# Rescheduling the next batch's QK projection and the V evacuation inside the attention step of a fused attention and FFN kernel

A Trainium2 kernel in raw Bass, reviewed for correctness before it was run.

## The reference

~~~python
import numpy as np
import jax
import jax.numpy as jnp
def _softmax(x, axis=-1):
    return jax.nn.softmax(x, axis=axis)
def _gelu(x):
    return jax.nn.gelu(x, approximate=True)
def _silu(x):
    return jax.nn.silu(x)
def _sigmoid(x):
    return jax.nn.sigmoid(x)
def _layernorm(x, axis=-1, eps=1e-05):
    m = jnp.mean(x, axis=axis, keepdims=True)
    v = jnp.var(x, axis=axis, keepdims=True)
    return (x - m) / jnp.sqrt(v + eps)
def _scatter_add(tgt, idx, src, axis=0):
    return tgt.at[idx].add(src)
def _segment_sum(src, seg, n):
    return jax.ops.segment_sum(src, seg, n)
kernel_name = 'mk_prb_d1_jaxref_r8_66ae17'
def setup_inputs(seed: int=0):
    np.random.seed(seed)
    _w = jnp.asarray
    def _L0_attn_setup():
        import jax, jax.numpy as jnp
        import numpy as np
        HIDDEN = 256
        HEADS = 16
        HEAD_DIM = HIDDEN // HEADS
        NEG = -10000000000.0
        key = jax.random.key(seed)
        k1, k2, k3 = jax.random.split(key, 3)
        x = jax.random.normal(k1, (2, 256, HIDDEN), dtype=jnp.float32)
        w_qkv = jax.random.normal(k2, (HIDDEN, 3 * HIDDEN), dtype=jnp.float32) / np.sqrt(HIDDEN)
        w_out = jax.random.normal(k3, (HIDDEN, HIDDEN), dtype=jnp.float32) / np.sqrt(HIDDEN)
        return {'x': x, 'w_qkv': w_qkv, 'w_out': w_out}
    _L0_attn_in = _L0_attn_setup()
    def _L0_ffn_setup():
        import jax, jax.numpy as jnp
        import numpy as np
        BF16 = jnp.bfloat16
        E4M3 = jnp.float8_e4m3fn
        FEATURES = 256
        HIDDEN = 1024
        B, S = (4, 256)
        def _qdot(x, w, out_dtype=BF16):
            return jnp.dot(x.astype(E4M3), w.astype(E4M3), preferred_element_type=out_dtype)
        key = jax.random.key(seed)
        k1, k2, k3 = jax.random.split(key, 3)
        x = jax.random.normal(k1, (B, S, FEATURES), dtype=BF16)
        w_gating = jax.random.normal(k2, (2, FEATURES, HIDDEN), dtype=jnp.float32) / np.sqrt(FEATURES)
        w_linear = jax.random.normal(k3, (HIDDEN, FEATURES), dtype=jnp.float32) / np.sqrt(HIDDEN)
        return {'x': x, 'w_gating': w_gating, 'w_linear': w_linear}
    _L0_ffn_in = _L0_ffn_setup()
    _d = {'L0_attn_x': _L0_attn_in['x'], 'L0_attn_w_qkv': _L0_attn_in['w_qkv'], 'L0_attn_w_out': _L0_attn_in['w_out'], 'L0_ffn_w_gating': _L0_ffn_in['w_gating'], 'L0_ffn_w_linear': _L0_ffn_in['w_linear']}
    _x0 = _d['L0_attn_x']
    _d['L0_attn_x'] = jax.random.normal(jax.random.fold_in(jax.random.key(seed), 1), (16, 256, 256), dtype=_x0.dtype)
    del _x0
    return _d
def reference(L0_attn_x, L0_attn_w_qkv, L0_attn_w_out, L0_ffn_w_gating, L0_ffn_w_linear):
    def _L0_attn_ref(x, w_qkv, w_out):
        import jax, jax.numpy as jnp
        import numpy as np
        HIDDEN = 256
        HEADS = 16
        HEAD_DIM = HIDDEN // HEADS
        NEG = -10000000000.0
        b, s, _ = x.shape
        qkv = x @ w_qkv
        qkv = qkv.reshape(b, s, 3, HEADS, HEAD_DIM)
        q, k, v = (qkv[:, :, 0], qkv[:, :, 1], qkv[:, :, 2])
        scale = jnp.sqrt(jnp.float32(HEAD_DIM)).astype(x.dtype)
        q = q / scale
        scores = jnp.einsum('bqhd,bkhd->bhqk', q, k)
        causal_mask = jnp.arange(s)[:, None] >= jnp.arange(s)[None, :]
        scores = jnp.where(causal_mask[None, None], scores, NEG)
        attn = jax.nn.softmax(scores, axis=-1)
        out = jnp.einsum('bhqk,bkhd->bqhd', attn, v).reshape(b, s, HIDDEN)
        return out @ w_out
    def _L0_ffn_ref(x, w_gating, w_linear):
        import jax, jax.numpy as jnp
        import numpy as np
        BF16 = jnp.bfloat16
        E4M3 = jnp.float8_e4m3fn
        FEATURES = 256
        HIDDEN = 1024
        B, S = (4, 256)
        def _qdot(x, w, out_dtype=BF16):
            return jnp.dot(x.astype(E4M3), w.astype(E4M3), preferred_element_type=out_dtype)
        ff_gate = _qdot(x, w_gating[0])
        gate_value = jax.nn.gelu(ff_gate)
        ff1 = _qdot(x, w_gating[1])
        activations = gate_value * ff1
        outputs = _qdot(activations, w_linear)
        return outputs
    x = L0_attn_x
    xn = _layernorm(x, axis=-1)
    x = x + _L0_attn_ref(xn, L0_attn_w_qkv, L0_attn_w_out) + _L0_ffn_ref(xn, L0_ffn_w_gating, L0_ffn_w_linear)
    return x
_drawn_inputs = setup_inputs
def setup_inputs(seed=0):
    import zlib
    import numpy as np
    out = dict(_drawn_inputs(seed))
    spreads = {}
    factors = {}
    for name, (base, spread) in spreads.items():
        noise = np.random.default_rng([zlib.crc32(name.encode()), seed]).standard_normal(out[name].shape)
        drawn = base * np.exp(spread * noise) if base else spread * noise
        out[name] = jnp.asarray(drawn.astype(out[name].dtype))
    for name, factor in factors.items():
        out[name] = (out[name] * factor).astype(out[name].dtype)
    return out
~~~

## The kernel before

This version passed the check below.

~~~python
from contextlib import ExitStack
import concourse.bass as bass
from concourse import mybir
F32 = mybir.dt.float32
F32R = mybir.dt.float32r
BF16 = mybir.dt.bfloat16
FP8 = mybir.dt.float8e4
ALU = mybir.AluOpType
ACT = mybir.ActivationFunctionType
AXIS_X = mybir.AxisListType.X
P = 128
EPS = 1e-5
MASKED = -1e30
def attention_ffn(nc, x, w_qkv, w_out, w_gating, w_linear, out):
    B, S, D = x.shape
    H = 16
    DH = D // H
    HID = w_linear.shape[0]
    KD = D // P
    TILES = B * S // P
    CT = 4
    C = CT * P
    CHUNKS = TILES // CT
    J = HID // P
    QT = S // P
    HG = 4
    G = H // HG
    N = 3 * G
    HALF = H // 2
    ROWS = 96
    Q_SCALE = DH ** -0.5
    QLO, QHI, KHI, KLO = range(4)
    x_tiles = x.rearrange("b (t p) d -> p (b t) d", p=P)
    out_tiles = out.rearrange("b (t p) d -> b p t d", p=P)
    xt_store = nc.dram_tensor("xt_store", (B, P, 2 * KD, S), F32, kind="Internal").ap()
    qk_store = nc.dram_tensor("qk_store", (2, 2, P, 4, S), F32, kind="Internal").ap()
    ctx = ExitStack()
    with ctx:
        def sb(name, shape, dt):
            return ctx.enter_context(nc.sbuf_tensor(name, shape, dt))
        def sem(name):
            return ctx.enter_context(nc.semaphore(name))
        xres = sb("xres", [P, TILES, D], F32)
        stack = [sb(f"stack{i}", [P, H, 2, S], F32R) for i in range(2)]
        arena = sb("arena", [P, G, N // G * 512], F32)
        wg_raw = arena[:, :, :].rearrange("p a b -> p (a b)")[:, 0:2 * KD * HID].rearrange("p (g k n) -> p g k n", g=2, k=KD)
        wl_raw = arena[:, :, :].rearrange("p a b -> p (a b)")[:, 2 * KD * HID:2 * KD * HID + J * D].rearrange("p (j n) -> p j n", j=J)
        w_raw = sb("w_raw", [P, KD, 4 * D], F32)
        wq_part = sb("wq_part", [P, 2, KD, 4 * D], F32R)
        wg8 = sb("wg8", [P, 2, KD, HID], FP8)
        wl8 = sb("wl8", [P, J, D], FP8)
        xn = sb("xn", [P, CT, D], F32)
        xt_part = sb("xt_part", [P, 2, KD, C], F32R)
        x8 = sb("x8", [P, KD, C], FP8)
        gate = sb("gate", [P, 2, C], BF16)
        act8 = sb("act8", [P, J, C], FP8)
        ffn = sb("ffn", [P, 2, 2, D], BF16)
        stats = sb("stats", [P, CT, 6], F32)
        mean_var = sb("mean_var", [P, CT, 2], F32)
        var_eps = sb("var_eps", [P, CT], F32)
        rstd = sb("rstd", [P, CT], F32)
        minus_half = sb("minus_half", [P, CT], F32)
        ident = sb("ident", [P, P], F32)
        causal = sb("causal", [P, QT, P], BF16)
        masked = sb("masked", [P, 3, 512], BF16)
        xs = [sb(f"xs{i}", [P, 2, KD, S], F32R) for i in range(2)]
        qk_part = sb("qk_part", [P, 2, 4, S], F32R)
        v_aug = [sb(f"v_aug{i}", [P, QT, H, 2 * DH], F32) for i in range(2)]
        row_max = sb("row_max", [P, QT, H], F32)
        neg_max = sb("neg_max", [H, S], F32R)
        o_raw = w_raw[:, 1, :].rearrange("p (g s) -> p g s", g=G)
        y = [w_raw[:, 0, i * QT * D:(i + 1) * QT * D].rearrange("p (t d) -> p t d", t=QT) for i in range(2)]
        r_den = sb("r_den", [P, QT, H], F32)
        o_norm = sb("o_norm", [P, QT, D], F32)
        ot_part = sb("ot_part", [P, 2, KD, S], F32R)
        bank = [ctx.enter_context(nc.psum_tensor(f"bank{i}", [P, 512], F32)) for i in range(6)]
        misc = ctx.enter_context(nc.psum_tensor("misc", [P, 2, 512], F32))
        gate_ps, up_ps, xt_ps, down_ps = bank[0:2], bank[2:4], bank[4:6], [misc[:, 0, :], misc[:, 1, :]]
        max_ps, exp_ps, pv_ps = bank[0:3], bank[3:5], bank[5]
        x_in = [sem(f"x_in{i}") for i in range(4)]
        wg_in = [sem(f"wg_in{i}") for i in range(2)]
        wl_in, wq_in = sem("wl_in"), sem("wq_in")
        wg_cast = sem("wg_cast")
        wl_cast, wq_scaled, wq_hi_done, wq_split = sem("wl_cast"), sem("wq_scaled"), sem("wq_hi_done"), sem("wq_split")
        const_step, consts = sem("const_step"), sem("consts")
        stats_step, stats_done, eps_added, rstd_done, xn_done = sem("stats_step"), sem("stats_done"), sem("eps_added"), sem("rstd_done"), sem("xn_done")
        xt_ready, xt_hi, x8_done, xt_lo, xt_stored = sem("xt_ready"), sem("xt_hi"), sem("x8_done"), sem("xt_lo"), sem("xt_stored")
        gate_ready, up_ready, gelu_done, act_done = sem("gate_ready"), sem("up_ready"), sem("gelu_done"), sem("act_done")
        down_ready, ffn_done, residual_done = sem("down_ready"), sem("ffn_done"), sem("residual_done")
        xs_in = [sem(f"xs_in{i}") for i in range(2)]
        qk_ready, qk_hi, qk_lo = sem("qk_ready"), sem("qk_hi"), sem("qk_lo")
        v_ready, v_done = sem("v_ready"), sem("v_done")
        qk_stored = [sem(f"qk_stored{i}") for i in range(2)]
        stacked = [sem(f"stacked{i}") for i in range(2)]
        max_ready, max_done = sem("max_ready"), sem("max_done")
        maxt_ready, neg_done, neg_in = sem("maxt_ready"), sem("neg_done"), sem("neg_in")
        exp_ready, exp_done, p_masked = sem("exp_ready"), sem("exp_done"), sem("p_masked")
        pv_ready, o_raw_done = sem("pv_ready"), sem("o_raw_done")
        o_ready, den_done, o_norm_done = sem("o_ready"), sem("den_done"), sem("o_norm_done")
        ot_ready, ot_hi, ot_lo = sem("ot_ready"), sem("ot_hi"), sem("ot_lo")
        y_ready, y_done = sem("y_ready"), sem("y_done")
        y_stored = [sem(f"y_stored{i}") for i in range(2)]
        block = ctx.enter_context(nc.Block())
        def ffn_steps(eng, step, project):
            step(0, True, True)
            with eng.Fori(1, CHUNKS - 2) as c:
                step(c, True, True)
            step(CHUNKS - 2, True, False)
            project()
            step(CHUNKS - 1, False, False)
        def at(c, n):
            return isinstance(c, int) and c == n
        def attention_steps(eng, step):
            step(0, 0)
            step(1, 1)
            with eng.Fori(1, B // 2 - 1) as pair:
                step(2 * pair, 2)
                step(2 * pair + 1, 3)
            for b in range(B - 2, B + 2):
                step(b, b)
        def has_max(k):
            return k < B
        def has_exp(k):
            return 1 <= k <= B
        def has_out(k):
            return 2 <= k <= B + 1
        def has_qk(k):
            return k + 2 < B
        def has_v(k):
            return k + 1 < B
        def settled(eng):
            eng.nop(nofuse=True)
        def load_xs(eng, b, k):
            src = xt_store[b] if isinstance(b, int) else xt_store[bass.ds(b, 1)].rearrange("b p k s -> (b p) k s")
            eng.dma_start(xs[k % 2][:, :, :, :].rearrange("p a k s -> p (a k) s").bitcast(F32), src).then_inc(xs_in[k % 2], 16)
        @block.sync
        def _(sp):
            def load_x(c, n, done):
                sp.dma_start(xres[:, c * CT:(c + n) * CT, :], x_tiles[:, c * CT:(c + n) * CT, :]).then_inc(done, 16)
            load_x(0, 1, x_in[0])
            for i in range(2):
                sp.dma_start(wg_raw[:, i], w_gating[i].rearrange("(k p) n -> p k n", p=P)).then_inc(wg_in[i], 16)
            load_x(1, 1, x_in[1])
            sp.dma_start(wl_raw, w_linear.rearrange("(j p) n -> p j n", p=P)).then_inc(wl_in, 16)
            load_x(2, 1, x_in[2])
            load_x(3, CHUNKS - 3, x_in[3])
            sp.dma_start(w_raw[:, :, 0:3 * D], w_qkv.rearrange("(k p) n -> p k n", p=P)).then_inc(wq_in, 16)
            sp.dma_start(w_raw[:, :, 3 * D:4 * D], w_out.rearrange("(k p) n -> p k n", p=P)).then_inc(wq_in, 16)
            def store_xt(c):
                sp.wait_ge(xt_lo, KD * (c + 1))
                for i in range(C // S):
                    sp.dma_start(xt_store[bass.ds(c * (C // S) + i, 1)].rearrange("b p k s -> (b p) k s"),
                                 xt_part[:, :, :, i * S:(i + 1) * S].rearrange("p a k s -> p (a k) s").bitcast(F32)
                                 ).then_inc(xt_stored, 16)
            with sp.Fori(0, CHUNKS - 2) as c:
                store_xt(c)
            def store_qk(b, k, u):
                sp.wait_ge(qk_lo, 2 * b + u + 1)
                sp.dma_start(qk_store[k % 2, u], qk_part[:, u, :, :].bitcast(F32)).then_inc(qk_stored[u], 16)
            def fill_stack(b, k, u):
                sp.wait_ge(qk_stored[u], 16 * (b + 1))
                settled(sp)
                if k < 2:
                    sp.wait_ge(consts, 2 + k)
                if k >= 2:
                    sp.wait_ge(exp_ready, N * (b - 2) + N // 2 * (u + 1))
                src = qk_store[k % 2, u].rearrange("(h d) s n -> d h s n", d=DH)
                dst = stack[k % 2][:, HALF * u:HALF * (u + 1), :, :].bitcast(F32)
                sp.dma_start(dst[0:DH], src[:, :, QHI:KLO, :]).then_inc(stacked[u], 16)
                for row, which, part in ((DH, 0, QLO), (DH, 1, KHI), (64, 0, QHI), (64, 1, KLO)):
                    sp.dma_start(dst[row:row + DH, :, which, :], src[:, :, part, :]).then_inc(stacked[u], 16)
            sp.wait_ge(xt_stored, 16 * (B - 4))
            load_xs(sp, 0, 0)
            load_xs(sp, 1, 1)
            store_xt(CHUNKS - 2)
            store_xt(CHUNKS - 1)
            for b in range(2):
                for u in range(2):
                    store_qk(b, b, u)
                if b == 0:
                    fill_stack(0, 0, 0)
                    fill_stack(0, 0, 1)
            def step(b, k):
                if k + 1 < B:
                    fill_stack(b + 1, k + 1, 0)
                if has_qk(k):
                    store_qk(b + 2, k + 2, 0)
                if has_out(k):
                    sp.wait_ge(y_done, b - 1)
                    sp.dma_start(out_tiles[b - 2] if isinstance(b, int) else
                                 out_tiles[bass.ds(b - 2, 1)].rearrange("b p t d -> (b p) t d"),
                                 y[k % 2][:, :, :]).then_inc(y_stored[k % 2], 16)
                if has_max(k):
                    sp.wait_ge(neg_done, b + 1)
                    sp.dma_start(stack[k % 2][ROWS:ROWS + 1, :, 0, :].bitcast(F32),
                                 neg_max[:, :].bitcast(F32)).then_inc(neg_in, 16)
                if k + 1 < B:
                    fill_stack(b + 1, k + 1, 1)
                if has_qk(k):
                    store_qk(b + 2, k + 2, 1)
            attention_steps(sp, step)
            for i in range(2):
                sp.wait_ge(y_stored[i], 16 * (B // 2))
        @block.gpsimd
        def _(pool):
            chain = [0]
            def link(ins):
                chain[0] += 1
                ins.then_inc(const_step, 1)
                pool.wait_ge(const_step, chain[0])
            nc.gpsimd.memset(minus_half[:], -0.5)
            nc.gpsimd.memset(ident[:], 0.0)
            link(nc.gpsimd.memset(causal[:], 0.0))
            link(nc.gpsimd.affine_select(ident[:], ident[:], pattern=[[1, P]], compare_op=ALU.not_equal, fill=1.0,
                                         base=0, channel_multiplier=-1))
            nc.gpsimd.affine_select(causal[:, 1, :], causal[:, 1, :], pattern=[[-1, P]], compare_op=ALU.is_ge,
                                    fill=MASKED, base=0, channel_multiplier=1).then_inc(consts, 1)
            def find_rstd(c):
                pool.wait_ge(stats_done, c + 1)
                settled(pool)
                nc.gpsimd.tensor_scalar(var_eps[:], mean_var[:, :, 1], EPS, None, ALU.add).then_inc(eps_added, 1)
                pool.wait_ge(eps_added, c + 1)
                nc.gpsimd.tensor_tensor(rstd[:], var_eps[:], minus_half[:], ALU.pow).then_inc(rstd_done, 1)
            def fill_constants(i):
                link(nc.gpsimd.memset(stack[i][ROWS:ROWS + 1, :, 1, :].bitcast(F32), 1.0))
                nc.gpsimd.memset(v_aug[i][:, :, :, :], 1.0).then_inc(consts, 1)
            find_rstd(0)
            link(nc.gpsimd.memset(stack[0][0:ROWS].bitcast(F32), 0.0))
            find_rstd(1)
            pool.wait_ge(wq_in, 32)
            nc.gpsimd.tensor_scalar(w_raw[:, :, 0:D], w_raw[:, :, 0:D], Q_SCALE, None, ALU.mult).then_inc(wq_scaled, 1)
            def step(c, has_next, has_stats):
                if has_stats:
                    find_rstd(c + 2)
                if at(c, 0):
                    pool.wait_ge(rstd_done, 3)
                    fill_constants(0)
                for i in range(2):
                    pool.wait_ge(ffn_done, 2 * c + i + 1)
                    t = c * CT + 2 * i
                    nc.gpsimd.tensor_tensor(xres[:, bass.ds(t, 2), :], xres[:, bass.ds(t, 2), :], ffn[:, i],
                                            ALU.add).then_inc(residual_done, 1)
            def second_stack():
                link(nc.gpsimd.memset(stack[1][0:ROWS].bitcast(F32), 0.0))
                fill_constants(1)
            ffn_steps(pool, step, second_stack)
            def mask_step(b, k):
                for g in range(G if has_exp(k) else 0):
                    for half, cols, width in ((0, 0, 2 * P), (1, HG * 2 * P, P)):
                        pool.wait_ge(exp_done, N * (b - 1) + 3 * g + 2 + half)
                        settled(pool)
                        diag = arena[:, g, cols:cols + HG * width].rearrange("p (h q) -> p h q", h=HG)[:, :, 0:P]
                        nc.gpsimd.affine_select(diag, diag, pattern=[[0, HG], [1, P]], compare_op=ALU.is_ge, fill=0.0,
                                                base=0, channel_multiplier=-1).then_inc(p_masked, 1)
            attention_steps(pool, mask_step)
        @block.vector
        def _(dve):
            def tile(c, i):
                return xres[:, bass.ds(c * CT + i, 1), :].rearrange("p a d -> p (a d)")
            def find_stats(c, i):
                if i == 0 and isinstance(c, int):
                    dve.wait_ge(x_in[min(c, 3)], 16)
                if i == 0 and not isinstance(c, int):
                    dve.wait_ge(x_in[3], 16)
                ins = nc.vector.bn_stats(stats[:, i, :], tile(c, i))
                if i == CT - 1:
                    ins.then_inc(stats_step, 1)
            def aggregate(c):
                dve.wait_ge(stats_step, c + 1)
                settled(dve)
                for i in range(CT):
                    last = nc.vector.bn_aggr(mean_var[:, i, :], stats[:, i, :])
                last.then_inc(stats_done, 1)
            def normalize(c, i):
                if i == 0:
                    dve.wait_ge(rstd_done, c + 1)
                    if not at(c, 0):
                        dve.wait_ge(xt_ready, KD * c)
                ins = nc.vector.tensor_scalar(xn[:, i, :], tile(c, i), mean_var[:, i, 0:1], rstd[:, i:i + 1],
                                              ALU.subtract, ALU.mult)
                if i == CT - 1:
                    ins.then_inc(xn_done, 1)
            def split_xt(c):
                for k in range(KD):
                    dve.wait_ge(x8_done, KD * c + k + 1)
                    nc.vector.tensor_tensor(xt_part[:, 1, k, :], xt_ps[k][:], xt_part[:, 0, k, :].bitcast(F32),
                                            ALU.subtract).then_inc(xt_lo, 1)
            for i in range(CT):
                find_stats(0, i)
            aggregate(0)
            for i in range(CT):
                normalize(0, i)
            dve.wait_ge(wg_in[1], 16)
            nc.vector.tensor_copy(wg8[:, 1], wg_raw[:, 1], saturate=False).then_inc(wg_cast, 1)
            for i in range(CT):
                find_stats(1, i)
            aggregate(1)
            split_xt(0)
            def step(c, has_next, has_stats):
                if at(c, CHUNKS - 2):
                    dve.wait_ge(wq_hi_done, 1)
                    nc.vector.tensor_tensor(wq_part[:, 1], w_raw[:, :, :], wq_part[:, 0].bitcast(F32),
                                            ALU.subtract).then_inc(wq_split, 1)
                for j in range(J):
                    dve.wait_ge(gelu_done, J * c + j + 1)
                    dve.wait_ge(up_ready, J * c + j + 1)
                    settled(dve)
                    nc.vector.tensor_tensor(act8[:, j, :], up_ps[j % 2][:], gate[:, j % 2, :], ALU.mult, saturate=False).then_inc(act_done, 1)
                    if has_next and j < CT:
                        normalize(c + 1, j)
                    if has_stats and j >= CT:
                        find_stats(c + 2, j - CT)
                if at(c, 0):
                    dve.wait_ge(wl_in, 16)
                    nc.vector.tensor_copy(wl8[:], wl_raw, saturate=False).then_inc(wl_cast, 1)
                if has_next:
                    split_xt(c + 1)
                if has_stats:
                    aggregate(c + 2)
            def split_qk(b, u):
                dve.wait_ge(qk_hi, 2 * b + u + 1)
                nc.vector.tensor_tensor(qk_part[:, u, QLO:KLO + 1:3, :], misc[:, 1 - u, :].rearrange("p (a s) -> p a s", a=2),
                                        qk_part[:, u, QHI:KLO, :].bitcast(F32), ALU.subtract).then_inc(qk_lo, 1)
            def first_batches():
                for b in range(2):
                    for u in range(2):
                        split_qk(b, u)
            ffn_steps(dve, step, first_batches)
            def attend(b, k):
                def find_max(n):
                    g, j = n // 3, n % 3
                    dve.wait_ge(max_ready, N * b + n + 1)
                    if n == 0 and k >= 1:
                        dve.wait_ge(maxt_ready, b)
                    settled(dve)
                    heads = HG if j == 0 else HG // 2
                    h = HG * g + (j - 1) * (HG // 2) if j else HG * g
                    qt, width = min(j, 1), 512 // heads
                    for i in range(heads):
                        last = nc.vector.tensor_tensor_reduce(
                            masked[:, n % 3, i * width:(i + 1) * width], max_ps[n % 3][:, i * width:(i + 1) * width],
                            causal[:, 1 - qt:2, :].rearrange("p a k -> p (a k)"), 1.0, -3e38,
                            ALU.add, ALU.max, row_max[:, qt, h + i:h + i + 1])
                    last.then_inc(max_done, 1)
                for n in range(N):
                    if has_max(k):
                        find_max(n)
                    if n == 2 and has_out(k):
                        o_ps = misc[:, :, :].rearrange("p t (h e) -> p t h e", h=H)
                        dve.wait_ge(o_ready, b - 1)
                        nc.vector.reciprocal(r_den[:], o_ps[:, :, :, DH]).then_inc(den_done, 1)
                        dve.wait_ge(den_done, b - 1)
                        nc.vector.tensor_tensor(o_norm[:, :, :].rearrange("p t (h d) -> p (t h) d", h=H),
                                                misc[:, :, :].rearrange("p t (h e) -> p (t h) e", h=H)[:, :, 0:DH],
                                                r_den[:, :, :].rearrange("p t h -> p (t h)").unsqueeze(2).broadcast_to([P, QT * H, DH]),
                                                ALU.mult).then_inc(o_norm_done, 1)
                    if n == 7 and has_qk(k):
                        split_qk(b + 2, 0)
                    if n == 6 and has_out(k):
                        dve.wait_ge(ot_hi, b - 1)
                        nc.vector.tensor_tensor(ot_part[:, 1], misc[:, 0, :].rearrange("p (c s) -> p c s", c=KD),
                                                ot_part[:, 0].bitcast(F32), ALU.subtract).then_inc(ot_lo, 1)
                    if n == 9 and has_out(k):
                        dve.wait_ge(y_ready, b - 1)
                        if k >= 4:
                            dve.wait_ge(y_stored[k % 2], 8 * (b - 2 - k % 2))
                        nc.vector.tensor_tensor(y[k % 2][:, :, :], misc[:, 1, :].rearrange("p (t d) -> p t d", t=QT),
                                                xres[:, bass.ds((b - 2) * QT, QT), :], ALU.add).then_inc(y_done, 1)
                if has_max(k):
                    dve.wait_ge(maxt_ready, b + 1)
                    if k >= 1:
                        dve.wait_ge(neg_in, 16 * b)
                    nc.vector.tensor_scalar(neg_max[:, :], misc[0:H, 1, 0:S], -1.0, None, ALU.mult).then_inc(neg_done, 1)
                if has_qk(k):
                    split_qk(b + 2, 1)
            attention_steps(dve, attend)
        @block.scalar
        def _(act):
            act.wait_ge(wg_in[0], 16)
            nc.scalar.copy(wg8[:, 0], wg_raw[:, 0], saturate=False).then_inc(wg_cast, 1)
            def evacuate_xt(c):
                for k in range(KD):
                    act.wait_ge(xt_ready, KD * c + k + 1)
                    if k == 0 and not (isinstance(c, int) and c == 0):
                        act.wait_ge(xt_stored, 16 * (C // S) * c)
                    nc.scalar.copy(xt_part[:, 0, k, :], xt_ps[k][:]).then_inc(xt_hi, 1)
                    nc.scalar.copy(x8[:, k, :], xt_ps[k][:], saturate=False).then_inc(x8_done, 1)
            evacuate_xt(0)
            def step(c, has_next, has_stats):
                if at(c, CHUNKS - 2):
                    act.wait_ge(wq_scaled, 1)
                    nc.scalar.copy(wq_part[:, 0], w_raw[:, :, :]).then_inc(wq_hi_done, 1)
                for j in range(J):
                    act.wait_ge(gate_ready, J * c + j + 1)
                    if j >= 2:
                        act.wait_ge(act_done, J * c + j - 1)
                    nc.scalar.activation(gate[:, j % 2, :], gate_ps[j % 2][:], ACT.Gelu_apprx_tanh).then_inc(gelu_done, 1)
                if has_next:
                    evacuate_xt(c + 1)
                for i in range(2):
                    act.wait_ge(down_ready, 2 * c + i + 1)
                    if not (isinstance(c, int) and c == 0):
                        act.wait_ge(residual_done, 2 * c + i - 1)
                    nc.scalar.copy(ffn[:, i], down_ps[i].rearrange("p (t d) -> p t d", t=2)).then_inc(ffn_done, 1)
            def evacuate_qk(b, k, u):
                act.wait_ge(qk_ready, 2 * b + u + 1)
                if k >= 1:
                    act.wait_ge(qk_stored[u], 16 * b)
                nc.scalar.copy(qk_part[:, u, QHI:KLO, :], misc[:, 1 - u, :].rearrange("p (a s) -> p a s", a=2)).then_inc(qk_hi, 1)
            def evacuate_v(b, k):
                act.wait_ge(v_ready, b + 1)
                if k < 2:
                    act.wait_ge(consts, 2 + k)
                if k >= 2:
                    act.wait_ge(pv_ready, 2 * (b - 1))
                nc.scalar.copy(v_aug[k % 2][:, :, :, 0:DH], misc[:, 1, :].rearrange("p (t h d) -> p t h d", t=QT, h=H)).then_inc(v_done, 1)
            def save_o(b, k, u):
                act.wait_ge(pv_ready, 2 * b + u + 1)
                if k >= 1:
                    act.wait_ge(o_ready, b)
                nc.scalar.copy(o_raw[:, 2 * u:2 * u + 2, :], pv_ps[:].rearrange("p (g s) -> p g s", g=2)).then_inc(o_raw_done, 1)
            def first_batches():
                for b in range(2):
                    for u in range(2):
                        evacuate_qk(b, b, u)
                evacuate_v(0, 0)
            ffn_steps(act, step, first_batches)
            def attend(b, k):
                if has_qk(k):
                    if k == 0:
                        act.wait_ge(xt_stored, 16 * B)
                    act.wait_ge(v_ready, b + 1)
                    load_xs(act, b + 2, k + 2)
                for n in range(N):
                    if has_exp(k):
                        g, j = n // 3, n % 3
                        act.wait_ge(exp_ready, N * (b - 1) + n + 1)
                        if k >= 2 and j == 0:
                            act.wait_ge(pv_ready, 2 * (b - 2) + g // 2 + 1)
                        nc.scalar.activation(arena[:, g, 512 * j:512 * (j + 1)], exp_ps[n % 2][:], ACT.Exp).then_inc(exp_done, 1)
                        if n == 8:
                            save_o(b - 1, k - 1, 0)
                    if n == 6 and has_qk(k):
                        evacuate_qk(b + 2, k + 2, 0)
                    if n == 5 and has_out(k):
                        act.wait_ge(ot_ready, b - 1)
                        nc.scalar.copy(ot_part[:, 0], misc[:, 0, :].rearrange("p (c s) -> p c s", c=KD)).then_inc(ot_hi, 1)
                if has_qk(k):
                    evacuate_qk(b + 2, k + 2, 1)
                if has_exp(k):
                    save_o(b - 1, k - 1, 1)
                if has_v(k):
                    evacuate_v(b + 1, k + 1)
            attention_steps(act, attend)
        @block.tensor
        def _(pe):
            def transpose_x(c):
                pe.wait_ge(xn_done, c + 1)
                for k in range(KD):
                    if not (isinstance(c, int) and c == 0):
                        pe.wait_ge(xt_lo, KD * (c - 1) + k + 1)
                    for i in range(CT):
                        last = nc.tensor.transpose(xt_ps[k][:, i * P:(i + 1) * P], xn[:, i, k * P:(k + 1) * P], ident[:])
                    last.then_inc(xt_ready, 1)
            pe.wait_ge(consts, 1)
            transpose_x(0)
            pe.wait_ge(wg_cast, 2)
            def step(c, has_next, has_stats):
                started = not (isinstance(c, int) and c == 0)
                pe.wait_ge(x8_done, KD * (c + 1))
                for j in range(J):
                    if started or j >= 2:
                        pe.wait_ge(gelu_done, J * c + j - 1)
                        settled(pe)
                    for k in range(KD):
                        last = nc.tensor.matmul(gate_ps[j % 2][:], wg8[:, 0, k, j * P:(j + 1) * P], x8[:, k, :],
                                                start=(k == 0), stop=(k == KD - 1))
                    last.then_inc(gate_ready, 1)
                    if started or j >= 2:
                        pe.wait_ge(act_done, J * c + j - 1)
                        settled(pe)
                    for k in range(KD):
                        last = nc.tensor.matmul(up_ps[j % 2][:], wg8[:, 1, k, j * P:(j + 1) * P], x8[:, k, :],
                                                start=(k == 0), stop=(k == KD - 1))
                    last.then_inc(up_ready, 1)
                if has_next:
                    transpose_x(c + 1)
                pe.wait_ge(act_done, J * (c + 1))
                if not started:
                    pe.wait_ge(wl_cast, 1)
                for i in range(2):
                    if at(c, CHUNKS - 1):
                        pe.wait_ge(*((qk_lo, 4) if i == 0 else (v_done, 1)))
                    elif started:
                        pe.wait_ge(ffn_done, 2 * (c - 1) + i + 1)
                        settled(pe)
                    for t in range(2):
                        for j in range(J):
                            tok = (2 * i + t) * P
                            last = nc.tensor.matmul(down_ps[i][:, t * D:(t + 1) * D], act8[:, j, tok:tok + P], wl8[:, j, :],
                                                    start=(j == 0), stop=(j == J - 1))
                    last.then_inc(down_ready, 1)
            TERMS = [(a, z, kt) for a, z in ((0, 0), (0, 1), (1, 0)) for kt in range(KD)]
            def project_qk(b, k, u):
                if u == 0:
                    pe.wait_ge(xs_in[k % 2], 8 * (b - k % 2) + 16)
                for s in range(2):
                    col = s * D + u * P
                    for i, (a, z, kt) in enumerate(TERMS):
                        last = nc.tensor.matmul(misc[:, 1 - u, s * S:(s + 1) * S], wq_part[:, a, kt, col:col + P],
                                                xs[k % 2][:, z, kt, :], start=(i == 0), stop=(i == len(TERMS) - 1))
                last.then_inc(qk_ready, 1)
            def project_v(b, k):
                for t in range(QT):
                    for i, (a, z, kt) in enumerate(TERMS):
                        last = nc.tensor.matmul(misc[:, 1, t * D:(t + 1) * D], xs[k % 2][:, z, kt, t * P:(t + 1) * P],
                                                wq_part[:, a, kt, 2 * D:3 * D], start=(i == 0), stop=(i == len(TERMS) - 1))
                last.then_inc(v_ready, 1)
            def first_batches():
                pe.wait_ge(wq_split, 1)
                pe.wait_ge(ffn_done, 2 * (CHUNKS - 1))
                for b in range(2):
                    for u in range(2):
                        if b == 1:
                            pe.wait_ge(qk_lo, u + 1)
                        project_qk(b, b, u)
                pe.wait_ge(qk_lo, 3)
                project_v(0, 0)
            ffn_steps(pe, step, first_batches)
            pe.wait_ge(act_done, J * CHUNKS)
            def attend(b, k):
                def max_scores(b, k, n):
                    g, j = n // 3, n % 3
                    st = stack[k % 2]
                    if n == 0:
                        pe.wait_ge(consts, 3)
                    if n % (N // 2) == 0:
                        pe.wait_ge(stacked[n // (N // 2)], 80 * (b + 1))
                    if k >= 1 or n >= 3:
                        pe.wait_ge(max_done, N * b + n - 2)
                    heads = HG if j == 0 else HG // 2
                    h0 = HG * g + (j - 1) * (HG // 2) if j else HG * g
                    width, qt = 512 // heads, min(j, 1)
                    view = max_ps[n % 3][:].rearrange("p (h s) -> p h s", h=heads)
                    for i in range(heads):
                        last = nc.tensor.matmul(view[:, i, :], st[0:ROWS, h0 + i, 0, qt * P:(qt + 1) * P],
                                                st[0:ROWS, h0 + i, 1, 0:width], start=True, stop=True)
                    last.then_inc(max_ready, 1)
                def exp_scores(n):
                    g, j = n // 3, n % 3
                    st = stack[(k - 1) % 2]
                    if n == 0:
                        pe.wait_ge(neg_in, 16 * b)
                    if k >= 2 or n >= 2:
                        pe.wait_ge(exp_done, N * (b - 1) + n - 1)
                    for i in range(2 if j < 2 else HG):
                        h = HG * g + 2 * j + i if j < 2 else HG * g + i
                        kt = 0 if j < 2 else 1
                        width = S - kt * P
                        last = nc.tensor.matmul(exp_ps[n % 2][:, i * width:(i + 1) * width],
                                                st[0:ROWS + 1, h, 1, kt * P:(kt + 1) * P],
                                                st[0:ROWS + 1, h, 0, kt * P:S], start=True, stop=True)
                    last.then_inc(exp_ready, 1)
                def times_v(g):
                    va = v_aug[(k - 1) % 2]
                    pe.wait_ge(p_masked, 2 * G * (b - 1) + 2 * (g + 1))
                    if g == 0:
                        pe.wait_ge(v_done, b)
                    if g % 2 == 0 and (g > 0 or k >= 2):
                        pe.wait_ge(o_raw_done, 2 * (b - 1) + g // 2)
                    at = (g % 2) * S
                    for kt in range(QT):
                        for i in range(HG):
                            cols = arena[:, g, i * S:(i + 1) * S] if kt == 0 else arena[:, g, HG * S + i * P:HG * S + (i + 1) * P]
                            last = nc.tensor.matmul(pv_ps[32 * i:32 * i + 32, at + kt * P:at + S], va[:, kt, HG * g + i, :], cols,
                                                    start=(kt == 0), stop=(kt == QT - 1), tile_position=(0, 32 * i),
                                                    skip_group_check=True)
                    if g % 2 == 1:
                        last.then_inc(pv_ready, 1)
                if k == 0:
                    max_scores(b, k, 0)
                    max_scores(b, k, 1)
                for n in range(N):
                    if has_max(k) and n + 2 < N:
                        max_scores(b, k, n + 2)
                    if has_exp(k):
                        exp_scores(n)
                        if n % 3 == 1 and n > 3:
                            times_v(n // 3 - 1)
                    if n == 1 and has_out(k):
                        pe.wait_ge(o_raw_done, 2 * (b - 1))
                        if has_v(k):
                            pe.wait_ge(qk_lo, 2 * b + 4)
                        pe.wait_ge(*((v_done, b + 1) if has_max(k) else (neg_done, B) if k == B else (y_done, b - 2)))
                        for t in range(QT):
                            for g in range(G):
                                last = nc.tensor.transpose(misc[:, t, g * P:(g + 1) * P], o_raw[:, g, t * P:(t + 1) * P], ident[:])
                        last.then_inc(o_ready, 1)
                    if n == 5 and has_qk(k):
                        pe.wait_ge(*((ffn_done, 2 * CHUNKS) if k == 0 else (v_done, 2) if k == 1 else (o_norm_done, b - 1)))
                        project_qk(b + 2, k + 2, 0)
                    if n == 4 and has_out(k):
                        pe.wait_ge(o_norm_done, b - 1)
                        for c in range(KD):
                            for t in range(QT):
                                last = nc.tensor.transpose(misc[:, 0, c * S + t * P:c * S + (t + 1) * P],
                                                           o_norm[:, t, c * P:(c + 1) * P], ident[:])
                        last.then_inc(ot_ready, 1)
                    if n == 7 and has_out(k):
                        pe.wait_ge(ot_lo, b - 1)
                        if has_qk(k):
                            pe.wait_ge(qk_lo, 2 * b + 5)
                        for t in range(QT):
                            for i, (a, z, c) in enumerate(TERMS):
                                last = nc.tensor.matmul(misc[:, 1, t * D:(t + 1) * D], ot_part[:, z, c, t * P:(t + 1) * P],
                                                        wq_part[:, a, c, 3 * D:4 * D], start=(i == 0), stop=(i == len(TERMS) - 1))
                        last.then_inc(y_ready, 1)
                if has_qk(k):
                    if k == 1:
                        pe.wait_ge(qk_lo, 6)
                    project_qk(b + 2, k + 2, 1)
                if has_max(k):
                    pe.wait_ge(max_done, N * (b + 1))
                    pe.wait_ge(*((y_done, b - 1) if has_out(k) else (qk_lo, 2 * b + 5)))
                    for t in range(QT):
                        last = nc.tensor.transpose(misc[0:H, 1, t * P:(t + 1) * P], row_max[:, t, :], ident[:])
                    last.then_inc(maxt_ready, 1)
                if has_max(k + 1):
                    max_scores(b + 1, k + 1, 0)
                if has_exp(k):
                    times_v(G - 1)
                if has_max(k + 1):
                    max_scores(b + 1, k + 1, 1)
                if has_v(k):
                    pe.wait_ge(neg_done, b + 1)
                    project_v(b + 1, k + 1)
            attention_steps(pe, attend)
_INS = ["L0_attn_x", "L0_attn_w_qkv", "L0_attn_w_out", "L0_ffn_w_gating", "L0_ffn_w_linear"]
_OUTS = [((16, 256, 256), "float32")]
def kernel(**inputs):
    import numpy as _np
    import concourse.bacc as _bacc
    from concourse import mybir as _mybir
    from concourse.bass_utils import run_bass_kernel_spmd as _run
    nc = _bacc.Bacc("TRN2", target_bir_lowering=False, num_devices=1)
    arrays, args = {}, []
    for name in _INS:
        a = _np.ascontiguousarray(inputs[name])
        arrays[f"in_{name}_dram"] = a
        args.append(nc.dram_tensor(f"in_{name}_dram", a.shape, _mybir.dt.from_np(a.dtype), kind="ExternalInput").ap())
    for i, (shape, dtype) in enumerate(_OUTS):
        dt = _mybir.dt.from_np(_np.dtype(dtype))
        args.append(nc.dram_tensor(f"out_{i}_dram", shape, dt, kind="ExternalOutput").ap())
    attention_ffn(nc, *args)
    r = _run(nc, [arrays], core_ids=[0])
    got = tuple(r.results[0][f"out_{i}_dram"] for i in range(len(_OUTS)))
    return got[0]
~~~

## The change

The change moves work on the shared `misc` PSUM banks earlier in each attention step, to shorten the tail between batches. The first half of batch b+2's QK projection moves from n == 5 to n == 3 on the tensor engine, and its evacuation and split move two slots earlier on the scalar and vector engines. The second half is cut into its Q and K parts, issued at n == 10 and n == 11, so that they fill gaps between score matmuls. The V evacuation moves from the end of one step to the start of the next, so that the `xs` prefetch is issued first.

~~~diff
--- before.py
+++ after.py
@@ -353,9 +353,9 @@
                         nc.vector.tensor_tensor(o_norm[:, :, :].rearrange("p t (h d) -> p (t h) d", h=H),
                                                 misc[:, :, :].rearrange("p t (h e) -> p (t h) e", h=H)[:, :, 0:DH],
                                                 r_den[:, :, :].rearrange("p t h -> p (t h)").unsqueeze(2).broadcast_to([P, QT * H, DH]),
                                                 ALU.mult).then_inc(o_norm_done, 1)
-                    if n == 7 and has_qk(k):
+                    if n == 5 and has_qk(k):
                         split_qk(b + 2, 0)
                     if n == 6 and has_out(k):
                         dve.wait_ge(ot_hi, b - 1)
                         nc.vector.tensor_tensor(ot_part[:, 1], misc[:, 0, :].rearrange("p (c s) -> p c s", c=KD),
@@ -430,8 +430,10 @@
                     if k == 0:
                         act.wait_ge(xt_stored, 16 * B)
                     act.wait_ge(v_ready, b + 1)
                     load_xs(act, b + 2, k + 2)
+                if 1 <= k < B:
+                    evacuate_v(b, k)
                 for n in range(N):
                     if has_exp(k):
                         g, j = n // 3, n % 3
                         act.wait_ge(exp_ready, N * (b - 1) + n + 1)
@@ -439,19 +441,17 @@
                             act.wait_ge(pv_ready, 2 * (b - 2) + g // 2 + 1)
                         nc.scalar.activation(arena[:, g, 512 * j:512 * (j + 1)], exp_ps[n % 2][:], ACT.Exp).then_inc(exp_done, 1)
                         if n == 8:
                             save_o(b - 1, k - 1, 0)
-                    if n == 6 and has_qk(k):
+                    if n == 4 and has_qk(k):
                         evacuate_qk(b + 2, k + 2, 0)
                     if n == 5 and has_out(k):
                         act.wait_ge(ot_ready, b - 1)
                         nc.scalar.copy(ot_part[:, 0], misc[:, 0, :].rearrange("p (c s) -> p c s", c=KD)).then_inc(ot_hi, 1)
                 if has_qk(k):
                     evacuate_qk(b + 2, k + 2, 1)
                 if has_exp(k):
                     save_o(b - 1, k - 1, 1)
-                if has_v(k):
-                    evacuate_v(b + 1, k + 1)
             attention_steps(act, attend)
         @block.tensor
         def _(pe):
             def transpose_x(c):
@@ -500,17 +500,18 @@
                             last = nc.tensor.matmul(down_ps[i][:, t * D:(t + 1) * D], act8[:, j, tok:tok + P], wl8[:, j, :],
                                                     start=(j == 0), stop=(j == J - 1))
                     last.then_inc(down_ready, 1)
             TERMS = [(a, z, kt) for a, z in ((0, 0), (0, 1), (1, 0)) for kt in range(KD)]
-            def project_qk(b, k, u):
+            def project_qk(b, k, u, parts=(0, 1)):
                 if u == 0:
                     pe.wait_ge(xs_in[k % 2], 8 * (b - k % 2) + 16)
-                for s in range(2):
+                for s in parts:
                     col = s * D + u * P
                     for i, (a, z, kt) in enumerate(TERMS):
                         last = nc.tensor.matmul(misc[:, 1 - u, s * S:(s + 1) * S], wq_part[:, a, kt, col:col + P],
                                                 xs[k % 2][:, z, kt, :], start=(i == 0), stop=(i == len(TERMS) - 1))
-                last.then_inc(qk_ready, 1)
+                if 1 in parts:
+                    last.then_inc(qk_ready, 1)
             def project_v(b, k):
                 for t in range(QT):
                     for i, (a, z, kt) in enumerate(TERMS):
                         last = nc.tensor.matmul(misc[:, 1, t * D:(t + 1) * D], xs[k % 2][:, z, kt, t * P:(t + 1) * P],
@@ -582,8 +583,12 @@
                     max_scores(b, k, 1)
                 for n in range(N):
                     if has_max(k) and n + 2 < N:
                         max_scores(b, k, n + 2)
+                    if n >= N - 2 and has_qk(k):
+                        if k == 1 and n == N - 2:
+                            pe.wait_ge(qk_lo, 6)
+                        project_qk(b + 2, k + 2, 1, (n - N + 2,))
                     if has_exp(k):
                         exp_scores(n)
                         if n % 3 == 1 and n > 3:
                             times_v(n // 3 - 1)
@@ -595,9 +600,9 @@
                         for t in range(QT):
                             for g in range(G):
                                 last = nc.tensor.transpose(misc[:, t, g * P:(g + 1) * P], o_raw[:, g, t * P:(t + 1) * P], ident[:])
                         last.then_inc(o_ready, 1)
-                    if n == 5 and has_qk(k):
+                    if n == 3 and has_qk(k):
                         pe.wait_ge(*((ffn_done, 2 * CHUNKS) if k == 0 else (v_done, 2) if k == 1 else (o_norm_done, b - 1)))
                         project_qk(b + 2, k + 2, 0)
                     if n == 4 and has_out(k):
                         pe.wait_ge(o_norm_done, b - 1)
@@ -614,12 +619,8 @@
                             for i, (a, z, c) in enumerate(TERMS):
                                 last = nc.tensor.matmul(misc[:, 1, t * D:(t + 1) * D], ot_part[:, z, c, t * P:(t + 1) * P],
                                                         wq_part[:, a, c, 3 * D:4 * D], start=(i == 0), stop=(i == len(TERMS) - 1))
                         last.then_inc(y_ready, 1)
-                if has_qk(k):
-                    if k == 1:
-                        pe.wait_ge(qk_lo, 6)
-                    project_qk(b + 2, k + 2, 1)
                 if has_max(k):
                     pe.wait_ge(max_done, N * (b + 1))
                     pe.wait_ge(*((y_done, b - 1) if has_out(k) else (qk_lo, 2 * b + 5)))
                     for t in range(QT):
~~~

## The check

The check is the build for the chip, then a run in the instruction-level simulator with its race detector on. The run must end, and the outputs must be finite and agree with the reference within bounds. The ways it can end:

A. it passes
B. a data race: two accesses to the same memory (SBUF, PSUM or DRAM) that nothing orders, a PSUM bank conflict among them
C. a semaphore race: a wait that different increments can meet, or an increment or clear that is not ordered with a wait and can change what the wait sees
D. deadlock or hang: instructions wait on each other for ever, whether the build finds the cycle, the simulator stops, or the run times out
E. NaN or inf turns up in an output or on the way
F. wrong values: finite, but they differ from the reference by more than the check allows
G. a read of memory that was never written or still holds another tile's data, or an access out of bounds
H. the build refuses the kernel: no space, an operand or instruction that the hardware rules do not allow, or a check of the builder such as low-precision accumulation
I. the chip stops the program with an error

## The review, before the run

The risk lies in the two `misc` banks. Bank 1 holds the u=0 projection, V, O (t=1), Y and the transposed maxima. Bank 0 holds the u=1 projection, O (t=0) and O-transposed. Constants: N=12, B=16; the steps are k=0, 1, then loop k=2/3 (b=2..13), then 14..17.

**Bank 1, u=0 projection at n == 3.**
- k=0: the wait is `ffn_done` 16, the last read of `down_ps[1]`. `v_done` 1 was waited for in the last FFN chunk.
- k=1: the wait is `v_done` 2, now signalled by `evacuate_v(1, 1)` at the start of scalar step 1. Its inputs (`v_ready` 2, `consts` 3) do not need tensor step 1, so there is no cycle.
- k>=2: `o_norm_done` b-1 covers both vector reads of O. `v_done` b+1 was waited for at n == 1.
- The next writer, Y at n == 7, still waits `qk_lo` 2b+5. That is exactly the u=0 split.

**Bank 0, u=1 projection at n == 10 and 11.**
- k=0: `qk_lo` 4 and `ffn_done` 16 are already waited for.
- k=1: `pe.wait_ge(qk_lo, 6)` stands before part 0 and covers the split of batch 2.
- k>=2: `qk_lo` 2b+4 at n == 1 and `ot_lo` b-1 at n == 7 cover every earlier reader. Nothing else touches bank 0 between n == 10 and 11.
- Part 1's `start` clears the bank's written bits and leaves the data (the Trainium skill, "PSUM — Partial Sum Buffer"). Part 0's group has already stopped, so its columns survive.
- `if 1 in parts` keeps one `qk_ready` per half. Its last matmul also covers part 0, since matmuls complete in program order (the Trainium skill, "TensorE: Matmul & The Clock Gate").

**V evacuation.** The calls are batch 0 in `first_batches`, then k=1..15, so `v_done` ends at 16 as before. `pv_ready` 2(b-1) counts batches 0..b-2, which protects `v_aug[k % 2]`. Parity matches in the loop. `load_xs` now goes first, but its `v_ready` b+1 still follows every read of that `xs` buffer.

**Orderings lost by moving earlier.**
- `qk_lo` 2b+5 no longer implies `find_max(6)` and `find_max(7)`. One remaining use is `store_qk(b+2, ., 0)`, which overwrites the DRAM that `fill_stack(b, ., 0)` reads.
- The split follows `find_max(5)`, which follows `max_scores(0)`, which waited `stacked[0]` 80(b+1). All five DMAs have therefore landed.
- The u=1 store still follows `find_max(11)` and hence `stacked[1]`.
- `qk_part` rewrites are guarded by `qk_stored[u]` 16(b+2), one DMA per batch and half. `qk_hi` orders the vector split after the scalar copy.
- `ot_hi` and `ot_lo` no longer precede the u=0 split, but their users wait on them explicitly.

**Deadlock, generic step k>=2.**
- Tensor n=3 needs `o_norm`, which needs `find_max(2)` (scores issued at n=0) and O at n=1.
- Scalar n=4 needs exp scores 4 and `qk_ready` 2b+5. The latter comes from tensor n=3, and exp scores 4 themselves wait for `exp_done` through n=2.
- Vector n=5 needs max scores 5 (tensor n=3) and `qk_hi`.
- Tensor n=7 needs `find_max(6)`, exp 5, `p_masked` for group 1, `ot_lo` and `qk_lo` 2b+5, and all are reachable from tensor n=6.
- The engines agree on the new order: QK half first, then O-transposed.
- Sync needs `qk_lo` 2b+5 only after `fill_stack(b+1, ., 0)`, which waits exp scores through n=5. Its earlier store, which scalar n=4 needs, belongs to the previous step.

**Bank conflicts.** Tensor O-transposes write bank 0 while the scalar engine reads bank 1. The vector split reads bank 1 while the scalar `ot_part` copy reads bank 0. The u=1 projection writes bank 0 while the vector Y add reads bank 1. Each pair is in different banks.

**Shapes and numerics.** Operands, term order and dtypes are unchanged. The part tuples are (0,) and (1,).

The least trusted place is `project_qk` for u=1 at n == 10, where safety in the loop rests on the `ot_lo` wait three slots earlier. That wait is under `has_out(k)`, true for every k>=2; k=0 and k=1 are covered separately.

Chances: A 90%, B 4%, C 1%, D 2%, E 0.5%, F 1%, G 0.5%, H 0.8%, I 0.2%.

Forecast: A

## The result

The version passed the check.

## Which parts matter

Each of these was run through the same check:

- the change without its part at lines 586 to 586 (from `if has_exp(k):`) of the kernel before: deadlocked ("DeadlockException: Deadlock detected! / simulate(): machine quiescent with 38 timeline(s) still parked — deadlock: /   core 0 I-141: parked on SemWait { wait: SyncWait { sync_type: semaphore, id: 136, ant_name: Some("qk_lo"), wait_mode: sem_ge_imm, wait_value: Some(6), wait_reg: None }, receive_overhead_ns: 0 }")

## Why

**From batch 2 on, the new block is the only producer of the second QK half.** The change deletes the tail call `project_qk(b + 2, k + 2, 1)` and adds `project_qk(b + 2, k + 2, 1, (n - N + 2,))` inside the loop. The run without that block deadlocked.

In that run, first batches and the u=0 half of batch 2 bring `qk_ready` and `qk_lo` to 5. The next waits, in code order, are:
- On sync, the last act of step 0 is `store_qk(2, 2, 1)`, which waits for `qk_lo` 2·2+1+1 = 6. With the block gone, no other wait in the code has that value, so it is the printed one.
- On vector, the last act of step 0 is `split_qk(2, 1)`, which waits for `qk_hi` 6.
- On scalar, after the loop of step 0, `evacuate_qk(2, 2, 1)` waits for `qk_ready` 6.
- On tensor, the next `qk_ready` increment would be at n == 3 of step 1. Before it, at n == 1, `max_scores(1, 1, 3)` waits for `max_done` 13, which vector gives only in step 1.

Sync thus waits for vector, vector for scalar, scalar for tensor, and tensor for vector. The message prints one of 38 parked timelines; the other links are deduced from the code. With the block present, tensor gives the sixth `qk_ready` at n == 11 of step 0.

**One increment per half.** `if 1 in parts:` lets only the K part signal. An unconditional increment would let `act.wait_ge(qk_ready, 2 * b + u + 1)` pass after the Q part, and scalar could read bank 0 while tensor still writes the K columns (not run).

**Bank 0, u=1 half.** For k >= 2, `pe.wait_ge(qk_lo, 2 * b + 4)` at n == 1 covers the previous batch's split. `pe.wait_ge(ot_lo, b - 1)` at n == 7 covers the last read of the transposed O. Both precede n == 10. Putting the block before n == 7 would lose the second (not run).

**Bank 1, u=0 half at n == 3.** For k >= 2, `o_norm_done` b-1 closes the reads of O, and `v_done` b+1 was awaited at n == 1. The next writer, Y at n == 7, waits for `qk_lo` 2b+5, which is this half's split.

**V evacuation.** `if 1 <= k < B: evacuate_v(b, k)` stands before scalar's loop. Tensor needs `v_done` 2 at n == 3 of step 1, and `v_done` b+1 at n == 1 for k = 2..15. Had `evacuate_v(b, k)` stood after the loop of the same step, scalar would wait for exp scores that tensor issues only past that wait: a deadlock (not run). The buffer stays safe through `pv_ready` 2(b-1), which counts batches 0 to b-2.

**DRAM `qk_store`.** The earlier u=0 split still follows `find_max(5)`. That follows `max_scores(0)`, which waited for `stacked[0]` 80(b+1), so the old contents have been read before the store for b+2.

**Not settled.** The cut run removed the `qk_lo` 6 wait on tensor together with the projection, so it does not show whether that wait is needed alone. It may be redundant: by step 1's n == 1, tensor waits for a vector instruction issued after that split. No run isolates the n == 3, 4, 5 moves or the V move.

## On a chip

The Trainium skill page "PSUM — Partial Sum Buffer" says the hardware does not arbitrate two engines on one bank and quadrant but raises an error, so a chip run rests on the same bank-by-bank waits in the code that the simulator accepted. Whether the new order is faster on a chip is shown by nothing here.

## The review in hindsight

The forecast was right. What decided it was naming, for each of the two `misc` banks, the next writer and the last reader with the exact wait values. For the u=1 half this was "`qk_lo` 2b+4 at n == 1 and `ot_lo` b-1 at n == 7 cover every earlier reader." The line "`if 1 in parts` keeps one `qk_ready` per half" closed the count that the later waits rest on. The review also asked which orderings the old, later position had given for free, and found the `qk_store` chain through `stacked[0]`.

One real gap is small. The deadlock walk is headed "generic step k>=2". Steps 0 and 1 get bank arguments and a note on `v_done` 2, but no full walk, although the one deadlock shown starts in step 0. The review also did not say that the new block had become the only source of the second half's `qk_ready` from batch 2 on. Neither gap changed the answer.

## What to carry to other kernels

When a producer is moved to another place in a step, check that the removal and the insertion make a pair: the run with the removal but without the insertion deadlocked. When one producer of matmuls is split in two and the waits on it keep their values, check that the increments per unit stay the same and that the last piece carries them. For a shared PSUM bank, list the last reader on each engine before each moved write and find its wait earlier in the writer's own stream, because the hardware does not arbitrate.
